# A change to a kernel

A Trainium2 kernel in Tile. Each change is traced through the code before it is run; then its result is given, and at the end why.

## The kernel

This version passes the check below. Parts that the changes do not touch are left out, as marked.

~~~python
from contextlib import ExitStack
import concourse.bass as bass
import concourse.tile as tile
from concourse import bass_isa, mybir
from concourse._compat import with_exitstack
from concourse.masks import make_identity
F32 = mybir.dt.float32
F32R = mybir.dt.float32r
BF16 = mybir.dt.bfloat16
U8 = mybir.dt.uint8
AF = mybir.ActivationFunctionType
ALU = mybir.AluOpType
AX = mybir.AxisListType
PSUM = bass.MemoryType.PSUM
P = 128
BN_EPS = 1e-6
LN_EPS = 1e-5
NEG_BIG = -9000000000000000.0
TINY = 1e-30
(G_ENC, B_ENC, MB_ENC, MG_ENC, MBETA_ENC, MB_DEC, MG_DEC, MBETA_DEC, Q_B, K_B) = range(10)
NPRM = 10
@with_exitstack
# ... lines 23 to 47 left out
):
    nc = tc.nc
    N, F = x.shape
    H = w0.shape[1]
    C = F // P
    NT = (N + P - 1) // P
    NFULL = N // P
    BLOCKS = [(i * P, min(P, N - i * P)) for i in range(NT)]
    BANK = 512
    const = ctx.enter_context(tc.tile_pool(name="const", bufs=1))
    big = ctx.enter_context(tc.tile_pool(name="big", bufs=1))
    small = ctx.enter_context(tc.tile_pool(name="small", bufs=4))
    ident = const.tile([P, P], F32, name="ident")
    make_identity(nc, ident)
    prm_sb = const.tile([P, NPRM, C], F32, name="prm_sb")
    nc.sync.dma_start(prm_sb, prm)
    rdeg = const.tile([P, NT], F32, name="rdeg")
    def rows_tile(name):
        return big.tile([P, NT, F], F32, tag="rows", name=name)
    def load_weight(pool, w, name):
        t = pool.tile([P, C, F], F32, tag=name, name=name)
        nc.sync.dma_start(t, w.rearrange("(c p) o -> p c o", p=P))
        return t
    def load_row(pool, v, name):
        t = pool.tile([P, F], F32, tag=name, name=name)
        nc.sync.dma_start(t, v.partition_broadcast(P))
        return t
    def inv_std(dst, var, eps):
        nc.vector.tensor_scalar(dst, var, eps, None, ALU.add)
        nc.scalar.activation(dst, dst, AF.Sqrt)
        nc.vector.reciprocal(dst, dst)
    def layer_norm(dst, y, n):
        st = small.tile([P, 6], F32, tag="ln_st", name="ln_st")
        nc.vector.bn_stats(st[:n], y)
        mv = small.tile([P, 2], F32, tag="ln_mv", name="ln_mv")
        nc.vector.bn_aggr(mv[:n], st[:n])
        rstd = small.tile([P, 1], F32, tag="ln_rstd", name="ln_rstd")
        inv_std(rstd[:n], mv[:n, 1:2], LN_EPS)
        nc.vector.tensor_scalar(dst, y, mv[:n, 0:1], rstd[:n], ALU.subtract, ALU.mult)
    def project_rows(ps, xt, w, n):
        for c in range(C):
            nc.tensor.matmul(ps[:n], xt[:, c, :n], w[:, c, :], start=(c == 0), stop=(c == C - 1))
    NHALF, HB, HP = 2, 3, 2
    HW = 2 * ((N + 3) // 4)
    assert HW <= HB * BANK and NT * P - N < P
    HSPAN = [(k * HW, min(HW, N - k * HW)) for k in range(NHALF)]
    BW = 2 * ((HW + 2 * HB - 1) // (2 * HB))
    HCH = [[(q * BW, min(BW, w - q * BW)) for q in range(HB)] for _, w in HSPAN]
    CHUNKS = [(h0 + q0, w) for (h0, _), ch in zip(HSPAN, HCH) for q0, w in ch]
    NCH = len(CHUNKS)
    SQ = 4
    SW = 2 * ((HW + 2 * SQ - 1) // (2 * SQ))
    SCH = [[(q * SW, min(SW, w - q * SW)) for q in range(SQ)] for _, w in HSPAN]
    BIG, GUARD = 1.0e30, 1.0 + 2.0**-21
    ALONE = 6
    KEPT = [(5, 13, 21), (3, 9, 15, 21)]
    zeros = const.tile([P, NT, NHALF], F32, name="zeros")
    nc.vector.memset(zeros, 0.0)
    dram = ctx.enter_context(tc.tile_pool(name="dram", bufs=1, space=bass.MemoryType.DRAM))
    adj_d = dram.tile([N, N], F32, name="adj_d")
    feats = ExitStack()
    pf = feats.enter_context(tc.tile_pool(name="feat", bufs=1))
    with ExitStack() as l0:
        p0 = l0.enter_context(tc.tile_pool(name="l0", bufs=1))
        kept_d = {
            (hf, p, jt): dram.tile([P, HP, HW], F32, name=f"kept_{hf}_{p}_{jt}")
# ... lines 114 to 118 left out
        f1_d = dram.tile([H, N], F32, name="f1_d")
        SR = SQ * SW // 17
        assert SR <= P and SR * 17 == SQ * SW
        sum_d = dram.tile([H, NHALF, SQ, SW], F32, name="sum_d")
        rs_d = dram.tile([H, NHALF, SQ, SW], F32, name="rs_d")
        def feat_tile(name):
            return pf.tile([P, C, N], F32, tag="feat", name=name)
        ones32 = p0.tile([P, 32], F32, name="ones32")
        nc.vector.memset(ones32, 1.0)
        f2h = p0.tile([P, NT, H], F32, name="f2h")
        bm1 = p0.tile([P, C], F32, name="bm1")
        nc.vector.tensor_scalar(bm1, prm_sb[:, MB_DEC, :], 1.0, None, ALU.subtract)
        w0T_sb = p0.tile([P, H, P], F32, name="w0T_sb")
# ... lines 132 to 134 left out
        def load_mlp(w, name):
            t = p0.tile([P, C, F], F32, tag="mlp_w", name=name)
            nc.sync.dma_start(t, w.rearrange("(c p) o -> p c o", p=P))
            return t
        def project(att, psum):
            held = p0.tile([P, C, F], F32, tag="mlp_w", name="held").rearrange("p c f -> p (c f)")
            w0x = held[:, : H * (P + 2)].rearrange("p (h e) -> p h e", h=H)
            nc.sync.dma_start(w0x[:, :, :P], w0)
            v12 = att.tile([P, H, 2], F32, tag="v12", name="v12", bufs=1)
# ... lines 144 to 147 left out
            pv = psum.tile([P, H, 2], F32, tag="psm0", name="pv")
# ... lines 149 to 155 left out
            f1b = att.tile([P, HP, HW], F32, tag="f1b", name="f1b")
            for k in range(HP):
                for q, (q0, w) in enumerate(HCH[0]):
                    pf = psum.tile([P, HP, BANK], F32, tag=f"po{q}", name="pf")[:, k, :]
# ... lines 160 to 164 left out
            for ci, (c0, w) in enumerate(CHUNKS):
                pf = psum.tile([P, BANK], F32, tag=f"psm{ci % 2}", name="pf")
# ... lines 167 to 174 left out
                f1c = att.tile([P, BW], F32, tag="rs", name="f1c")
                nc.vector.tensor_copy(f1c[:, :w], pf[:, :w])
                nc.gpsimd.dma_start(f1_d[:, c0 : c0 + w], f1c[0 : 32 * H : 32, :w])
            for jt, (j0, n) in enumerate(BLOCKS):
                pxw = psum.tile([P, H // HP, BANK], F32, tag=f"po{jt % HB}", name="pxw")
# ... lines 180 to 201 left out
        def spread_sums(att, hf, p):
            w = HSPAN[hf][1]
            t = att.tile([P, HP, HW], F32, tag="rb", name="rb", bufs=1)
# ... lines 205 to 216 left out
        def attention_pass(values, first, att, psum, finish, f1b=None):
            def count(hf, jt, att, a=None):
                h0, w = HSPAN[hf]
                j0, n = BLOCKS[jt]
                if a is None:
                    a = att.tile([P, HW], F32, tag="a", name="a", bufs=3)
                    nc.sync.dma_start(a[:n, :w], adj_d[j0 : j0 + n, h0 : h0 + w])
                z = att.tile([P, HW], U8, tag="z", name="z", bufs=1)
# ... lines 225 to 233 left out
            def form(hf, p, jt, att, prepare, f1b, tv):
                h0, w = HSPAN[hf]
                j0, n = BLOCKS[jt]
                a = att.tile([P, HW], F32, tag="a", name="a", bufs=4 if first else 3)
                src = adjT if prepare else adj_d
                nc.sync.dma_start(a[:n, :w], src[j0 : j0 + n, h0 : h0 + w])
                if prepare:
                    z = att.tile([P, HW], F32, tag="z", name="z", bufs=1)
# ... lines 242 to 260 left out
            for hf, (h0, w) in enumerate(HSPAN):
                for p in range(H // HP):
                    prepare = first and p == 0
                    if f1b is None or not prepare or hf > 0:
                        f1b = att.tile([P, HP, HW], F32, tag="f1b", name="f1b", bufs=2)
# ... lines 266 to 270 left out
                    both = [
                        psum.tile([P, HP, BANK], F32, tag=f"po{q}", name="po", bufs=1)
# ... lines 273 to 276 left out
                    if first:
                        sums = [
                            psum.tile([P, BANK], F32, tag=f"psm{k}", name="psm", bufs=1)
# ... lines 280 to 282 left out
                    for jt, (j0, n) in enumerate(BLOCKS):
                        t = att.tile([P, HP, HW], F32, tag="t", name="t", bufs=4)
# ... lines 285 to 326 left out
        def elu(pool, ps, w, bias=None, less=-1.0, dst=None):
            r = pool.tile([P, BW], F32, tag="elu_r", name="elu_r", bufs=4)[:, :w]
            m = pool.tile([P, BW], F32, tag="elu_m", name="elu_m", bufs=2)[:, :w]
            if bias is None:
                nc.scalar.activation(m, ps, AF.Exp)
            else:
                nc.scalar.activation(m, ps, AF.Exp, bias=bias)
            nc.vector.tensor_scalar(r, ps, less, -1.0, ALU.add, ALU.max)
            dst = r if dst is None else dst
            nc.vector.scalar_tensor_tensor(dst, m, 1.0, r, ALU.min, ALU.add)
            return dst
        def stats_tile(name, k):
            return p0.tile([P, C, k, 6], F32, tag=name, name=name)
        def batch_scale(stats, gamma, name):
            mv = pf.tile([P, C, 2], F32, name=f"{name}_mv")
            for c in range(C):
                nc.vector.bn_aggr(mv[:, c, :], stats[:, c].rearrange("p k s -> p (k s)"))
            scale = pf.tile([P, C], F32, name=f"{name}_scale")
            inv_std(scale, mv[:, :, 1], BN_EPS)
            nc.vector.tensor_tensor(scale, scale, prm_sb[:, gamma, :], ALU.mult)
            return scale, mv[:, :, 0]
        def batch_shift(scale, mean, beta, name):
            shift = pf.tile([P, C], F32, name=f"{name}_shift")
            nc.vector.tensor_tensor(shift, mean, scale, ALU.mult)
            nc.vector.tensor_tensor(shift, prm_sb[:, beta, :], shift, ALU.subtract)
            return shift
        def small_product(ps, w, v):
            for o in range(C):
                for c in range(C):
                    nc.tensor.matmul(
                        ps[:, o : o + 1],
                        w[:, c, o * P : (o + 1) * P],
                        v[:, c : c + 1],
                        start=(c == 0),
                        stop=(c == C - 1),
                    )
            return ps
        stats = stats_tile("stats_a", SQ * NHALF)
        bias = p0.tile([P, 2, C], F32, name="enc_bias")
        with (
            tc.tile_pool(name="att_a", bufs=2) as att,
            tc.tile_pool(name="ps_a", bufs=1, space=PSUM) as psum,
        ):
# ... lines 370 to 372 left out
            def keep(hf, p, po, sums):
# ... lines 374 to 376 left out
                elif hf == 0 and p == 1:
                    ps = psum.tile([P, HP, BANK], F32, tag="po0", name="ps_beta")[:, 0, :C]
# ... lines 379 to 387 left out
                sm = [att.tile([P, BW], F32, tag="rs", name="sm") for _ in range(HP)]
                if not final:
# ... lines 390 to 396 left out
                    few = att.tile([SR, HP, 17], F32, tag="few", name="few", bufs=1)
# ... lines 398 to 412 left out
                sel = att.tile([P, HW], F32, tag="a", name="sel", bufs=4)
# ... lines 414 to 418 left out
                for k in range(HP):
# ... lines 420 to 423 left out
                    for r, (q0, qw) in enumerate(SCH[hf]):
                        pb = psum.tile(
# ... lines 426 to 439 left out
        with (
            tc.tile_pool(name="att_c", bufs=1) as att,
            tc.tile_pool(name="ps_c", bufs=1, space=PSUM) as psum,
        ):
# ... lines 444 to 456 left out
            for ci, (c0, w) in enumerate(CHUNKS):
                pss = []
                for o in range(C):
                    if o % HP == 0:
                        slot = (C * ci + o) // HP % HB
                        pair = psum.tile([P, HP, BANK], F32, tag=f"po{slot}", name="ps_mlp")
# ... lines 463 to 472 left out
                    if ci == 0 and o == 0:
                        pm = small_product(
                            psum.tile([P, C], F32, tag="misc", name="ps_mean", bufs=2),
                            enc_w,
                            mean1,
                        )
                        nc.vector.tensor_tensor(bias[:, 0, :], bias[:, 0, :], pm, ALU.subtract)
                        nc.vector.tensor_scalar(
                            bias[:, 1, :], bias[:, 0, :], 1.0, None, ALU.subtract
                        )
                for o in range(C):
                    dst = ft[:, o, c0 : c0 + w]
                    r = elu(
                        att, pss[o][:, :w], w, bias[:, 0, o : o + 1], bias[:, 1, o : o + 1]
                    )
                    nc.vector.scalar_tensor_tensor(
                        dst, dst, scale1[:, o : o + 1], r, ALU.mult, ALU.add
                    )
                    nc.vector.bn_stats(stats[:, o, ci, :], dst)
                while turned < NT and sum(BLOCKS[turned]) <= c0 + w:
                    j0, n = BLOCKS[turned]
                    tp = psum.tile([P, C, P], F32, tag="misc", name="tp_emb", bufs=2)
                    for c in range(C):
                        nc.tensor.transpose(tp[:n, c, :], ft[:, c, j0 : j0 + n], ident)
                    nc.scalar.copy(emb[:n, turned, :], tp[:n].rearrange("p c d -> p (c d)"))
                    turned += 1
            scale2, mean2 = batch_scale(stats, MG_ENC, "bn2")
# ... lines 500 to 504 left out
            def decode(hf, p, po, rb):
                h0, w = HSPAN[hf]
                if p == 0:
                    linked = att.tile([P, HW], BF16, tag="linked", name="linked")
# ... lines 509 to 514 left out
                for k in range(HP):
                    h = HP * p + k
                    for q, (q0, qw) in enumerate(HCH[hf]):
                        nc.vector.scalar_tensor_tensor(
                            t[:, h, q0 : q0 + qw],
                            po[HB * k + q][:, :qw],
                            scale2[:, h : h + 1],
                            rb[:, k, q0 : q0 + qw],
                            ALU.mult,
                            ALU.mult,
                        )
                for k in range(HP):
                    h = HP * p + k
                    for q, (q0, qw) in enumerate(HCH[hf]):
                        y = t[:, h, q0 : q0 + qw]
                        nc.vector.scalar_tensor_tensor(
                            y, y, shift2[:, h : h + 1], linked[:, q0 : q0 + qw], ALU.add, ALU.mult
                        )
                        ps = psum.tile([P, BANK], F32, tag="misc", name="ps_y", bufs=2)
                        nc.tensor.matmul(
                            ps[:, :qw], w0T_sb[:, h, :], y, start=True, stop=True
                        )
                        elu(att, ps[:, :qw], qw, dst=y)
                if p + 1 < H // HP:
                    return
                for q, (q0, qw) in enumerate(HCH[hf]):
                    rs = []
                    for o in range(C):
                        ps = psum.tile([P, BANK], F32, tag="misc", name="ps_dec", bufs=2)
                        for c in range(C):
                            nc.tensor.matmul(
                                ps[:, :qw],
                                dec_w[:, c, o * P : (o + 1) * P],
# ... lines 548 to 560 left out
                    for o in range(C):
                        dst = t[:, o, q0 : q0 + qw]
                        nc.vector.tensor_tensor(dst, dst, rs[o], ALU.add)
                        nc.vector.bn_stats(stats[:, o, HB * hf + q, :], dst)
            attention_pass(emb, False, att, psum, decode)
        dsum = small.tile([P, NT], F32, tag="dsum", name="dsum")
        nc.vector.tensor_reduce(dsum, zeros, AX.X, ALU.add)
        nc.vector.tensor_scalar(dsum, dsum, -1.0, float(N), ALU.mult, ALU.add)
        nc.vector.reciprocal(rdeg, dsum)
        xs = rows_tile("xs")
        for it, (i0, n) in enumerate(BLOCKS):
            nc.sync.dma_start(xs[:n, it, :], x[i0 : i0 + n, :])
        scale3, mean3 = batch_scale(stats, MG_DEC, "bn3")
        shift3 = batch_shift(scale3, mean3, MBETA_DEC, "bn3")
    with (
        tc.tile_pool(name="l1", bufs=1) as p1,
        tc.tile_pool(name="l1ps", bufs=2, space=PSUM) as psum,
    ):
        hid_hi = p1.tile([P, NT, F], F32R, name="hid_hi")
        hid_lo = p1.tile([P, NT, F], F32R, name="hid_lo")
# ... lines 581 to 583 left out
        with tc.tile_pool(name="l1a", bufs=1) as pre:
# ... lines 585 to 587 left out
            for c0, w in CHUNKS:
                for c in range(C):
                    cols = ot[:, c, c0 : c0 + w]
                    by, plus = scale3[:, c : c + 1], shift3[:, c : c + 1]
                    if c % 2:
                        nc.scalar.activation(cols, cols, AF.Identity, bias=plus, scale=by)
                    else:
                        nc.vector.tensor_scalar(cols, cols, by, plus, ALU.mult, ALU.add)
                while turned < NT and sum(BLOCKS[turned]) <= c0 + w:
                    it = turned
                    i0, n = BLOCKS[it]
                    xr = xs[:n, it, :]
                    tp = psum.tile([P, C, P], F32, tag="po0", name="tp_out")
                    for c in range(C):
                        nc.tensor.transpose(tp[:n, c, :], ot[:, c, i0 : i0 + n], ident)
                    nc.vector.tensor_tensor(
                        xr, tp[:n].rearrange("p c d -> p (c d)"), xr, ALU.add
                    )
                    layer_norm(xr, xr, n)
                    tp = psum.tile([P, C, P], F32, tag="tp", name="tp")
                    for c in range(C):
                        nc.tensor.transpose(
                            tp[:, c, :n], xs[:n, it, c * P : (c + 1) * P], ident[:n, :n]
                        )
                    xt = pre.tile([P, C, P], F32, tag="xt", name="xt", bufs=2)
                    nc.scalar.copy(xt[:, :, :n], tp[:, :, :n])
                    ps = psum.tile([P, F], F32, tag="po1", name="ps_hid")
                    project_rows(ps, xt, w1_sb, n)
                    full = pre.tile([P, F], F32, tag="full", name="full", bufs=2)
                    nc.vector.tensor_tensor(full[:n], ps[:n], b1_sb[:n], ALU.add)
                    nc.vector.tensor_copy(hid_hi[:n, it, :], full[:n])
                    nc.vector.tensor_tensor(
                        hid_lo[:n, it, :],
                        full[:n],
                        hid_hi[:n, it, :].bitcast(F32),
                        ALU.subtract,
                    )
                    turned += 1
        with tc.tile_pool(name="l1w", bufs=2) as work:
            G = 4
            for g in range(0, NT, G):
                group = range(g, min(g + G, NT))
                c0 = g * P
                w = min(N, c0 + G * P) - c0
                pos = {
                    it: psum.tile([P, F], F32, tag=f"po{it - g}", name="ps_nb", bufs=1 + (it - g < 2))
                    for it in group
                }
                for jt, (j0, m) in enumerate(BLOCKS):
                    raw = work.tile([P, G * P], F32, tag="raw", name="raw", bufs=5)
                    a = work.tile([P, G * P], F32R, tag="at", name="at", bufs=3)
                    if m < P or w < len(group) * P:
                        nc.vector.memset(raw[:, : len(group) * P], 0.0)
                    nc.sync.dma_start(raw[:m, :w], adjT[j0 : j0 + m, c0 : c0 + w])
                    nc.vector.tensor_scalar(
                        a[:, : len(group) * P], raw[:, : len(group) * P], 0.0, None, ALU.not_equal
                    )
                    for it in group:
                        at = a[:, (it - g) * P : (it - g + 1) * P]
                        for k, half in enumerate((hid_hi, hid_lo)):
                            nc.tensor.matmul(
                                pos[it],
                                at,
                                half[:, jt, :],
                                start=(jt == 0 and k == 0),
                                stop=(jt == NT - 1 and k == 1),
                            )
                for it in group:
                    n = BLOCKS[it][1]
                    y = work.tile([P, F], F32, tag="y", name="y1")
                    nc.vector.scalar_tensor_tensor(
                        y[:n], pos[it][:n], rdeg[:n, it : it + 1], xs[:n, it, :], ALU.mult, ALU.add
                    )
                    layer_norm(xs[:n, it, :], y[:n], n)
    feats.close()
    featp = ctx.enter_context(tc.tile_pool(name="featp", bufs=1))
    lonely = NT % 3 == 1
    GROUPS = [list(range(g, min(g + 3, NT))) for g in range(0, NT - lonely, 3)]
    if lonely:
        GROUPS[-1].append(NT - 1)
    GSPAN = [(g[0] * P, sum(BLOCKS[it][1] for it in g)) for g in GROUPS]
    GW = max(w for _, w in GSPAN)
    GB = max(len(g) for g in GROUPS)
    ones = const.tile([P, P], F32, name="ones")
    nc.vector.memset(ones, 1.0)
    def key_tile(name):
        return featp.tile([P, C, N], F32, tag="keys", name=name)
    def transpose_block(psum, dst, it):
        n = BLOCKS[it][1]
        tp = psum.tile([P, C, P], F32, tag="tp", name="tp")
        for c in range(C):
            nc.tensor.transpose(
                tp[:, c, :n], xs[:n, it, c * P : (c + 1) * P], ident[:n, :n]
            )
        nc.vector.tensor_copy(dst, tp[:, :, :n])
    def project_wide(psum, w, xt, width, put):
        for o in range(C):
            ps = psum.tile([P, BANK], F32, tag="tp", name="ps_wide")
            for c in range(C):
                nc.tensor.matmul(
                    ps[:, :width],
                    w[:, c, o * P : (o + 1) * P],
                    xt(c),
                    start=(c == 0),
                    stop=(c == C - 1),
                )
            put(o, ps[:, :width])
    def softmax_layer(keys, values, query, score, weigh, finish, after=None):
        AHEAD = 3
        with (
            tc.tile_pool(name="att", bufs=2) as att,
            tc.tile_pool(name="att_ps", bufs=2, space=PSUM) as psum,
        ):
            def load_a(gi, jt):
                c0, w = GSPAN[gi]
                j0, m = BLOCKS[jt]
                a = att.tile([P, GW], F32, tag="a", name="a_cols", bufs=5)
                nc.sync.dma_start(a[:m, :w], adjT[j0 : j0 + m, c0 : c0 + w])
                return a
            def one_score(st, jt):
                c0, w = GSPAN[st["gi"]]
                j0, m = BLOCKS[jt]
                a = load_a(st["gi"], jt)
                ps = psum.tile([P, BANK], F32, tag="ps_s", name="ps_s")
                for c in range(C):
                    nc.tensor.matmul(
                        ps[:m, :w],
                        keys[:, c, j0 : j0 + m],
                        st["q"][:, c, :],
                        start=(c == 0),
                        stop=(c == C - 1),
                    )
                e = att.tile([P, GW], F32, tag="e", name="e", bufs=NT + AHEAD + 2)
                score(att, e[:m, :w], ps[:m, :w], a[:m, :w], m, w)
                st["e"].append(e)
                if jt == 1:
                    st["mx"] = att.tile([P, GW], F32, tag="mx", name="mx")
                    nc.vector.tensor_tensor(
                        st["mx"][:, :w], st["e"][0][:, :w], e[:, :w], ALU.max
                    )
                elif jt > 1:
                    mx = st["mx"][:m, :w]
                    nc.vector.tensor_tensor(mx, mx, e[:m, :w], ALU.max)
            def spread_max(st):
                gi = st["gi"]
                c0, w = GSPAN[gi]
                k = len(GROUPS[gi])
                tp = psum.tile([P, C, P], F32, tag="tp", name="tp_mx")
                nm = small.tile([P, GB], F32, tag="nm", name="nm")
                dg = att.tile([P, GB, P], F32, tag="dg", name="dg", bufs=1)
                for b, it in enumerate(GROUPS[gi]):
                    n = BLOCKS[it][1]
                    nc.tensor.transpose(
                        tp[:n, b, :], st["mx"][:, b * P : b * P + n], ident
                    )
                    nc.vector.tensor_reduce(
                        nm[:n, b : b + 1], tp[:n, b, :], AX.X, ALU.max, negate=True
                    )
                    nc.vector.tensor_scalar(
                        dg[:n, b, :n], ident[:n, :n], nm[:n, b : b + 1], None, ALU.mult
                    )
                pb = psum.tile([P, BANK], F32, tag="tp", name="pb")
                full = sum(BLOCKS[it][1] == P for it in GROUPS[gi])
                nc.tensor.matmul(
                    pb[:, : full * P],
                    ones,
                    dg[:, :full, :].rearrange("p b i -> p (b i)"),
                    start=True,
                    stop=True,
                )
                for b in range(full, k):
                    n = BLOCKS[GROUPS[gi][b]][1]
                    nc.tensor.matmul(
                        pb[:, b * P : b * P + n], ones[:n], dg[:n, b, :n], start=True, stop=True
                    )
                st["nmax"] = att.tile([P, GW], F32, tag="nmax", name="nmax")
                nc.scalar.copy(st["nmax"][:, :w], pb[:, :w])
            def one_sum(st, jt):
                gi = st["gi"]
                c0, w = GSPAN[gi]
                j0, m = BLOCKS[jt]
                e = st["e"][jt][:m, :w]
                nc.vector.tensor_tensor(e, e, st["nmax"][:m, :w], ALU.add)
                nc.scalar.activation(e, e, AF.Exp)
                if jt == 0:
                    st["acc"] = att.tile([P, GW], F32, tag="acc", name="acc")
                    nc.vector.tensor_copy(st["acc"][:, :w], e)
                    st["po"] = [
                        psum.tile([P, F], F32, tag=f"po{b}", name="po", bufs=1)
                        for b in range(C if after is not None else len(GROUPS[gi]))
                    ]
                else:
                    acc = st["acc"][:m, :w]
                    nc.vector.tensor_tensor(acc, acc, e, ALU.add)
                if weigh:
                    weigh(e, load_a(gi, jt)[:m, :w])
                if after is not None:
                    for f in range(C):
                        nc.tensor.matmul(
                            st["po"][f][:, :w],
                            values[:m, jt, f * P : (f + 1) * P],
                            e,
                            start=(jt == 0),
                            stop=(jt == NT - 1),
                        )
                    return
                for b, it in enumerate(GROUPS[gi]):
                    n = BLOCKS[it][1]
                    nc.tensor.matmul(
                        st["po"][b][:n],
                        e[:, b * P : b * P + n],
                        values[:m, jt, :],
                        start=(jt == 0),
                        stop=(jt == NT - 1),
                    )
            def end(st):
                gi = st["gi"]
                w = GSPAN[gi][1]
                if after is not None:
                    oT = att.tile([P, C, GW], F32, tag="oT", name="oT", bufs=1)
                    for f in range(C):
                        nc.scalar.copy(oT[:, f, :w], st["po"][f][:, :w])
                pr = psum.tile([P, BANK], F32, tag="tp", name="pr")
                for b, it in enumerate(GROUPS[gi]):
                    n = BLOCKS[it][1]
                    nc.tensor.matmul(
                        pr[:n, b : b + 1],
                        st["acc"][:, b * P : b * P + n],
                        ones[:, 0:1],
                        start=True,
                        stop=True,
                    )
                    rs = small.tile([P, 1], F32, tag="rs", name="rs")
                    nc.vector.reciprocal(rs[:n], pr[:n, b : b + 1])
                    if after is None:
                        finish(it, att, st["po"][b][:n], rs[:n])
                        continue
                    ps = psum.tile([P, F], F32, tag="tp", name="ps_o")
                    for c in range(C):
                        nc.tensor.matmul(
                            ps[:n],
                            oT[:, c, b * P : b * P + n],
                            after[:, c, :],
                            start=(c == 0),
                            stop=(c == C - 1),
                        )
                    finish(it, att, ps[:n], rs[:n])
            def begin(gi):
                return {"gi": gi, "e": [], "q": query(gi, att, psum)}
            now = begin(0)
            for jt in range(NT):
                one_score(now, jt)
            for gi in range(len(GROUPS)):
                last = gi + 1 == len(GROUPS)
                ahead = None if last else begin(gi + 1)
                for k in range(NT + AHEAD):
                    if not last and k < NT:
                        one_score(ahead, k)
                    if k == 0:
                        spread_max(now)
                    if k >= AHEAD:
                        one_sum(now, k - AHEAD)
                end(now)
                now = ahead
    hT = key_tile("hT")
    l2_values = ExitStack()
    store = l2_values.enter_context(tc.tile_pool(name="store", bufs=1))
    sup = store.tile([P, NT, F], F32, name="sup")
    natt = const.tile([P, NT], F32, name="natt")
    nc.vector.memset(natt, -3.0e38)
    with (
        tc.tile_pool(name="l2", bufs=1) as p2,
        tc.tile_pool(name="l2w", bufs=2) as work,
        tc.tile_pool(name="l2ps", bufs=4, space=PSUM) as psum,
    ):
        ew_sb = load_weight(p2, edge_w, "ew_sb")
        w2_sb = load_weight(p2, w2, "w2_sb")
        nw_sb = load_row(p2, node_w, "nw_sb")
        for gi, group in enumerate(GROUPS):
            c0, w = GSPAN[gi]
            xt = work.tile([P, C, GW], F32, tag="xt", name="xt_g")
            for b, it in enumerate(group):
                n = BLOCKS[it][1]
                transpose_block(psum, xt[:, :, b * P : b * P + n], it)
            project_wide(
# ... lines 873 to 875 left out
                w,
                lambda o, ps: nc.scalar.copy(hT[:, o, c0 : c0 + w], ps),
            )
            for b, it in enumerate(group):
                n = BLOCKS[it][1]
                ps = psum.tile([P, F], F32, tag="pr", name="ps_sup")
                for c in range(C):
                    nc.tensor.matmul(
                        ps[:n],
                        xt[:, c, b * P : b * P + n],
# ... lines 886 to 888 left out
                    )
                nc.scalar.copy(sup[:n, it, :], ps[:n])
                xn = work.tile([P, F], F32, tag="xn", name="xn")
                nc.vector.scalar_tensor_tensor(
# ... lines 893 to 895 left out
                    nw_sb[:n],
                    ALU.mult,
                    ALU.mult,
                    accum_out=natt[:n, it : it + 1],
                )
        m1 = small.tile([P, 1], F32, tag="m1", name="m1")
        nc.vector.tensor_reduce(m1, natt, AX.X, ALU.max)
        m2 = small.tile([P, 1], F32, tag="m2", name="m2")
        nc.gpsimd.partition_all_reduce(m2, m1, P, bass_isa.ReduceOp.max)
        nc.vector.tensor_scalar(m2, m2, -1.0, None, ALU.mult)
        s1 = small.tile([P, 1], F32, tag="s1", name="s1")
        nc.scalar.activation(natt, natt, AF.Exp, bias=m2, accum_out=s1)
        s2 = small.tile([P, 1], F32, tag="s2", name="s2")
        nc.gpsimd.partition_all_reduce(s2, s1, P, bass_isa.ReduceOp.add)
        nc.vector.reciprocal(s2, s2)
        nc.vector.tensor_scalar(natt, natt, s2, None, ALU.mult)
    with tc.tile_pool(name="l2c", bufs=1) as p2:
        b2_sb = load_row(p2, b2, "b2_sb")
        def masked(att, e, ps, a, m, w):
            neg = att.tile([P, GW], F32, tag="neg", name="neg")
            nc.vector.tensor_scalar(neg[:m, :w], a, 0.0, NEG_BIG, ALU.is_le, ALU.mult)
            nc.vector.tensor_tensor(e, ps, neg[:m, :w], ALU.add)
        def times_adj(e, a):
            nc.vector.tensor_tensor(e, e, a, ALU.mult)
        def finish2(it, att, po, rs):
            n = BLOCKS[it][1]
            y = att.tile([P, F], F32, tag="y", name="y2")
            nc.gpsimd.tensor_tensor(y[:n], xs[:n, it, :], b2_sb[:n], ALU.add)
            nc.vector.tensor_tensor(rs, rs, natt[:n, it : it + 1], ALU.mult)
            nc.vector.scalar_tensor_tensor(y[:n], po, rs, y[:n], ALU.mult, ALU.add)
            layer_norm(xs[:n, it, :], y[:n], n)
        softmax_layer(
            hT,
            sup,
            lambda gi, att, psum: hT[:, :, GSPAN[gi][0] : GSPAN[gi][0] + GSPAN[gi][1]],
            masked,
            times_adj,
            finish2,
        )
    l2_values.close()
    xT3 = key_tile("xT3")
    with tc.tile_pool(name="l3c", bufs=1) as p3:
        qscale = float(1.0 / F**0.5)
        mqk = p3.tile([P, C, F], F32, name="mqk")
        uq = p3.tile([P, C], F32, name="uq")
        wv_sb = load_weight(p3, wv, "wv_sb")
        bv_sb = load_row(p3, bv, "bv_sb")
        with (
            tc.tile_pool(name="l3", bufs=1) as p3a,
            tc.tile_pool(name="l3ps", bufs=2, space=PSUM) as psum,
        ):
            wts = []
            for w, name in ((wq, "wq"), (wk, "wk")):
                raw = load_weight(p3a, w, f"{name}_sb")
                wt = p3a.tile([P, C, F], F32, name=f"{name}T")
                for o in range(C):
                    tp = psum.tile([P, C, P], F32, tag="tp", name="tp_w")
                    for c in range(C):
                        nc.tensor.transpose(tp[:, c, :], raw[:, c, o * P : (o + 1) * P], ident)
                    nc.scalar.copy(wt[:, o, :], tp.rearrange("p c d -> p (c d)"))
                wts.append(wt)
            wqT, wkT = wts
            for c in range(C):
                ps = psum.tile([P, F], F32, tag="tp", name="ps_m")
                for o in range(C):
                    nc.tensor.matmul(
                        ps,
                        wqT[:, o, c * P : (c + 1) * P],
# ... lines 964 to 966 left out
                    )
                nc.vector.tensor_scalar(mqk[:, c, :], ps, qscale, None, ALU.mult)
            pu = psum.tile([P, F], F32, tag="tp", name="ps_u")
            for c in range(C):
                for o in range(C):
                    nc.tensor.matmul(
                        pu[:, c : c + 1],
                        wkT[:, o, c * P : (c + 1) * P],
# ... lines 975 to 977 left out
                    )
            nc.vector.tensor_scalar(uq, pu[:, :C], qscale, None, ALU.mult)
            for it, (i0, n) in enumerate(BLOCKS):
                transpose_block(psum, xT3[:, :, i0 : i0 + n], it)
        def query(gi, att, psum):
            c0, w = GSPAN[gi]
            q = att.tile([P, C, GW], F32, tag="q", name="q")
            project_wide(
                psum,
                mqk,
                lambda c: xT3[:, c, c0 : c0 + w],
                w,
                lambda o, ps: nc.scalar.activation(
                    q[:, o, :w], ps, AF.Identity, bias=uq[:, o : o + 1]
                ),
            )
            return q[:, :, :w]
        def biased(att, e, ps, a, m, w):
            nc.vector.scalar_tensor_tensor(e, a, 2.0, ps, ALU.mult, ALU.add)
        def finish3(it, att, po, rs):
            i0, n = BLOCKS[it]
            y = att.tile([P, F], F32, tag="y", name="y3")
            nc.gpsimd.tensor_tensor(y[:n], xs[:n, it, :], bv_sb[:n], ALU.add)
            nc.vector.scalar_tensor_tensor(y[:n], po, rs, y[:n], ALU.mult, ALU.add)
            layer_norm(y[:n], y[:n], n)
            nc.gpsimd.dma_start(out[i0 : i0 + n, :], y[:n])
        softmax_layer(xT3, xs, query, biased, None, finish3, after=wv_sb)
def _laid_out(i):
    import numpy as np
    def cols(v):
        return np.asarray(v).reshape(4, 128).T
    prm = [
        "L0_gnn_enc_bn_gamma",
# ... lines 1011 to 1020 left out
    w0, v = np.asarray(i["L0_gnn_W"]), np.asarray(i["L0_gnn_V"])
    return {
        "x": i["x"],
        "xT": np.asarray(i["x"]).T,
# ... lines 1025 to 1044 left out
def kernel(**inputs):
    import numpy as np
    import concourse.bacc as bacc
    from concourse.bass_utils import run_bass_kernel_spmd
    nc = bacc.Bacc("TRN2", target_bir_lowering=False, num_devices=1)
    arrays, args = {}, []
    for name, a in _laid_out(inputs).items():
        a = np.ascontiguousarray(a)
        arrays[f"in_{name}_dram"] = a
        args.append(
            nc.dram_tensor(
                f"in_{name}_dram", a.shape, mybir.dt.from_np(a.dtype), kind="ExternalInput"
            ).ap()
        )
    args.append(
        nc.dram_tensor("out_0_dram", inputs["x"].shape, F32, kind="ExternalOutput").ap()
# ... lines 1061 to 1063 left out
    r = run_bass_kernel_spmd(nc, [arrays], core_ids=[0])
    return r.results[0]["out_0_dram"]
~~~

## The check

Each version is built for the chip and then run in the instruction-level simulator with its race detector on. The run must end, and the outputs must be finite and agree with the reference within bounds. A version can fail by a data race, a semaphore race, a deadlock, NaN or inf, wrong values, a read of memory that it has not written, or a refusal by the build. The simulator fills memory that was never written with NaN and refuses most reads of bytes that still belong to an earlier tile. Tile gives a tile its slot at its first write; tiles of one tag take their slots in the order in which the code first writes them, while other ready work may be reordered; a deadlock over slots is found when the kernel is built. The race detector takes semaphore waits and drains, with what follows from them, as order. Queue order serves between TensorE's matmuls and transposes, except in the row-tile case below; on another engine it does not order a compute instruction's write after an earlier compute instruction's read, whatever the distance. It also counts as data races, when nothing orders them, two engines on one PSUM bank and 32-partition quadrant, reads included; two matmuls from different row tiles of one tiling mode into one bank and quadrant; and two Pool instructions in which different Q7 cores both read or both write the same 16 partitions, the cores being counted from each operand's start partition. A wait on an engine's compute instruction covers its earlier compute instructions. Most reads of SBUF or PSUM bytes last written under another tensor's name are refused, padding included.

## Change 1, to the kernel above

~~~diff
--- before.py
+++ after.py
@@ -661,8 +661,9 @@
                     layer_norm(xs[:n, it, :], y[:n], n)
     feats.close()
     featp = ctx.enter_context(tc.tile_pool(name="featp", bufs=1))
-    lonely = NT % 3 == 1
-    GROUPS = [list(range(g, min(g + 3, NT))) for g in range(0, NT - lonely, 3)]
+    GROUP = 3
+    lonely = NT % GROUP == 1
+    GROUPS = [list(range(g, min(g + GROUP, NT))) for g in range(0, NT - lonely, GROUP)]
     if lonely:
         GROUPS[-1].append(NT - 1)
     GSPAN = [(g[0] * P, sum(BLOCKS[it][1] for it in g)) for g in GROUPS]
@@ -692,8 +693,22 @@
                     stop=(c == C - 1),
                 )
             put(o, ps[:, :width])
-    def softmax_layer(keys, values, query, score, weigh, finish, after=None):
+    def softmax_layer(keys, values, query, score, weigh, finish, after=None, mirror=False):
         AHEAD = 3
+        HOME = {it: gi for gi, group in enumerate(GROUPS) for it in group}
+        def key_order(gi):
+            if not mirror:
+                return list(range(NT))
+            early = [jt for jt in range(NT) if HOME[jt] < gi]
+            late = [jt for jt in range(NT) if HOME[jt] >= gi]
+            place = {jt: (k + 0.5) / len(early) for k, jt in enumerate(early)}
+            place |= {jt: (k + 0.5) / len(late) for k, jt in enumerate(late)}
+            return sorted(place, key=place.get)
+        kept = {
+            (g, gi): dram.tile([GSPAN[gi][1], GSPAN[g][1]], F32, name=f"scores_{g}_{gi}")
+            for gi in range(len(GROUPS) if mirror else 0)
+            for g in range(gi)
+        }
         with (
             tc.tile_pool(name="att", bufs=2) as att,
             tc.tile_pool(name="att_ps", bufs=2, space=PSUM) as psum,
@@ -704,28 +719,56 @@
                 a = att.tile([P, GW], F32, tag="a", name="a_cols", bufs=5)
                 nc.sync.dma_start(a[:m, :w], adjT[j0 : j0 + m, c0 : c0 + w])
                 return a
-            def one_score(st, jt):
-                c0, w = GSPAN[st["gi"]]
+            def load_kept(gi, jt):
+                g = HOME[jt]
+                src = kept[g, gi][:, j_in(jt)]
+                s = att.tile([P, GB, P], F32, tag="sm", name="s_kept", bufs=4)
+                full = sum(BLOCKS[it][1] == P for it in GROUPS[gi])
+                nc.sync.dma_start(
+                    s[:, :full, :], src[: full * P].rearrange("(b p) j -> p b j", p=P)
+                )
+                for b in range(full, len(GROUPS[gi])):
+                    n = BLOCKS[GROUPS[gi][b]][1]
+                    nc.sync.dma_start(s[:n, b, :], src[b * P : b * P + n])
+                return s
+            def j_in(jt):
+                b = jt - GROUPS[HOME[jt]][0]
+                return slice(b * P, b * P + BLOCKS[jt][1])
+            def one_score(st, k):
+                gi, jt = st["gi"], st["order"][k]
+                c0, w = GSPAN[gi]
                 j0, m = BLOCKS[jt]
-                a = load_a(st["gi"], jt)
+                a = load_a(gi, jt)
                 ps = psum.tile([P, BANK], F32, tag="ps_s", name="ps_s")
-                for c in range(C):
-                    nc.tensor.matmul(
-                        ps[:m, :w],
-                        keys[:, c, j0 : j0 + m],
-                        st["q"][:, c, :],
-                        start=(c == 0),
-                        stop=(c == C - 1),
-                    )
+                if mirror and HOME[jt] < gi:
+                    s = load_kept(gi, jt)
+                    for b, it in enumerate(GROUPS[gi]):
+                        n = BLOCKS[it][1]
+                        nc.tensor.transpose(
+                            ps[:, b * P : b * P + n], s[:n, b, :], ident[:n, :n]
+                        )
+                else:
+                    for c in range(C):
+                        nc.tensor.matmul(
+                            ps[:m, :w],
+                            keys[:, c, j0 : j0 + m],
+                            st["q"][:, c, :],
+                            start=(c == 0),
+                            stop=(c == C - 1),
+                        )
+                if mirror and HOME[jt] > gi:
+                    s = att.tile([P, GROUP * P], F32, tag="sraw", name="s_raw", bufs=3)
+                    nc.scalar.copy(s[:m, :w], ps[:m, :w])
+                    nc.gpsimd.dma_start(kept[gi, HOME[jt]][j_in(jt), :], s[:m, :w])
                 e = att.tile([P, GW], F32, tag="e", name="e", bufs=NT + AHEAD + 2)
-                score(att, e[:m, :w], ps[:m, :w], a[:m, :w], m, w)
+                score(e[:m, :w], ps[:m, :w], a[:m, :w])
                 st["e"].append(e)
-                if jt == 1:
+                if k == 1:
                     st["mx"] = att.tile([P, GW], F32, tag="mx", name="mx")
                     nc.vector.tensor_tensor(
                         st["mx"][:, :w], st["e"][0][:, :w], e[:, :w], ALU.max
                     )
-                elif jt > 1:
+                elif k > 1:
                     mx = st["mx"][:m, :w]
                     nc.vector.tensor_tensor(mx, mx, e[:m, :w], ALU.max)
             def spread_max(st):
@@ -762,14 +805,14 @@
                     )
                 st["nmax"] = att.tile([P, GW], F32, tag="nmax", name="nmax")
                 nc.scalar.copy(st["nmax"][:, :w], pb[:, :w])
-            def one_sum(st, jt):
-                gi = st["gi"]
+            def one_sum(st, k):
+                gi, jt = st["gi"], st["order"][k]
                 c0, w = GSPAN[gi]
                 j0, m = BLOCKS[jt]
-                e = st["e"][jt][:m, :w]
+                e = st["e"][k][:m, :w]
                 nc.vector.tensor_tensor(e, e, st["nmax"][:m, :w], ALU.add)
                 nc.scalar.activation(e, e, AF.Exp)
-                if jt == 0:
+                if k == 0:
                     st["acc"] = att.tile([P, GW], F32, tag="acc", name="acc")
                     nc.vector.tensor_copy(st["acc"][:, :w], e)
                     st["po"] = [
@@ -787,8 +830,8 @@
                             st["po"][f][:, :w],
                             values[:m, jt, f * P : (f + 1) * P],
                             e,
-                            start=(jt == 0),
-                            stop=(jt == NT - 1),
+                            start=(k == 0),
+                            stop=(k == NT - 1),
                         )
                     return
                 for b, it in enumerate(GROUPS[gi]):
@@ -797,8 +840,8 @@
                         st["po"][b][:n],
                         e[:, b * P : b * P + n],
                         values[:m, jt, :],
-                        start=(jt == 0),
-                        stop=(jt == NT - 1),
+                        start=(k == 0),
+                        stop=(k == NT - 1),
                     )
             def end(st):
                 gi = st["gi"]
@@ -833,10 +876,12 @@
                         )
                     finish(it, att, ps[:n], rs[:n])
             def begin(gi):
-                return {"gi": gi, "e": [], "q": query(gi, att, psum)}
+                return {
+                    "gi": gi, "e": [], "q": query(gi, att, psum), "order": key_order(gi)
+                }
             now = begin(0)
-            for jt in range(NT):
-                one_score(now, jt)
+            for k in range(NT):
+                one_score(now, k)
             for gi in range(len(GROUPS)):
                 last = gi + 1 == len(GROUPS)
                 ahead = None if last else begin(gi + 1)
@@ -911,10 +956,11 @@
         nc.vector.tensor_scalar(natt, natt, s2, None, ALU.mult)
     with tc.tile_pool(name="l2c", bufs=1) as p2:
         b2_sb = load_row(p2, b2, "b2_sb")
-        def masked(att, e, ps, a, m, w):
-            neg = att.tile([P, GW], F32, tag="neg", name="neg")
-            nc.vector.tensor_scalar(neg[:m, :w], a, 0.0, NEG_BIG, ALU.is_le, ALU.mult)
-            nc.vector.tensor_tensor(e, ps, neg[:m, :w], ALU.add)
+        neg_big = p2.tile([P, 1], F32, name="neg_big")
+        nc.vector.memset(neg_big, NEG_BIG)
+        def masked(e, ps, a):
+            nc.scalar.activation(a, a, AF.Identity, bias=neg_big[: a.shape[0]], scale=1.0e38)
+            nc.vector.scalar_tensor_tensor(e, a, NEG_BIG, ps, ALU.max, ALU.min)
         def times_adj(e, a):
             nc.vector.tensor_tensor(e, e, a, ALU.mult)
         def finish2(it, att, po, rs):
@@ -931,6 +977,7 @@
             masked,
             times_adj,
             finish2,
+            mirror=True,
         )
     l2_values.close()
     xT3 = key_tile("xT3")
@@ -992,7 +1039,7 @@
                 ),
             )
             return q[:, :, :w]
-        def biased(att, e, ps, a, m, w):
+        def biased(e, ps, a):
             nc.vector.scalar_tensor_tensor(e, a, 2.0, ps, ALU.mult, ALU.add)
         def finish3(it, att, po, rs):
             i0, n = BLOCKS[it]
~~~

### Trace

1. The diff, hunk by hunk.
 - `GROUP = 3` names the literal. `GROUPS` keeps the same formula.
 - `softmax_layer` gains `mirror`, `HOME`, `key_order` and DRAM tiles `scores_{g}_{gi}`.
 - `load_kept` adds SBUF tag `sm` (4 slots) and sync-queue loads.
 - `one_score` goes by `order[k]`. It fills `ps_s` by transposes for earlier groups, and otherwise by matmuls. For later groups it copies into tag `sraw` (3 slots) and stores through `nc.gpsimd.dma_start`.
 - `one_sum` uses `order[k]`, `st["e"][k]`, and start/stop flags on `k`.
 - `begin` adds `order`; the first loop is renamed.
 - `masked` loses tag `neg`, gains `neg_big`, and writes `a` in place. `biased` changes signature.
 - `mirror=True` is passed for layer 2 only.

2. Sizes. `KEPT` names block 21, so NT is likely at least 22. `SR * 17 == SQ * SW` with SW even makes `SQ * SW` a multiple of 136. The value 1360 gives N of about 2706 to 2720 and NT = 22. The next value, 1496, needs N near 2980. The `lonely` code and 21 as the last kept block suit N = 2708, which is used below: last block 20 rows, HW = 1354, SW = 340, SR = 80. `f1c[0 : 32 * H : 32]` bounds H at 4, `p == 1` exists, and `scale2[:, h]` ties H to C, so C = 4 and F = 512. `GROUPS` has six groups of 3 and a last of [18, 19, 20, 21]. Hence GW = 404 and GB = 4.

3. Does `key_order` put the short block where full partitions are read? `k == 0` copies `e` into `acc[:, :w]`, and `k == 1` reads all partitions of two `e` tiles.
 - gi = 0: `early` is empty, its comprehension divides nothing, and the order is 0..21.
 - gi = 1: late places are 0.026, 0.079, 0.132 and early ones start at 0.167, so the order begins 3, 4, 5, 0. Block 21 is last.
 - gi = 3: nine early, thirteen late; the first two are 9 (0.038) and 0 (0.056).
 - gi = 6: early places are 0.028, 0.083, 0.139 and late ones 0.125, 0.375, 0.625, 0.875. The order begins 0, 1, 18, 2, and block 21 comes at position 19.
 Both places always get 128-row blocks. Later uses slice `[:m]`.

4. Is a middle matmul with K = 20 harmful? In group 6 block 21 adds 20 rows between full blocks. `start=(k == 0)` and `stop=(k == NT - 1)` follow the new order, so exactly one first matmul opens each bank. Both operands start at partition 0, so no second row tile is involved.

5. Do stored and loaded scores match? For g = 0 and jt = 3, `kept[0, 1][0:128, :]` receives rows of keys and 384 columns of queries. Group 1 with jt = 0 reads columns 0:128, all 384 rows, as `p b j`. The transpose of `s[:n, b, :]` gives 128 keys by n queries. Keys and query are both `hT`, so the product is symmetric. Last pair: `kept[5, 6]` is [404, 384]; rows 384:404 come from m = 20, and the load takes three full blocks and then `src[384:404]`. `sraw` is 384 wide, and only groups 0 to 5 store, all of width 384. Every loaded byte has a writer under its own name.

6. Can a load run ahead of its store? Group g's scores are all issued before `begin(g + 1)`. The store goes out on gpsimd and the load on sync; the Trainium skill's DMA page says queues do not order such a pair and a completion wait is needed. The tiles come from the Tile pool `dram`, as `adj_d` does, so the write and read are a tracked dependency with a generated wait.

7. PSUM. A `ps_s` tile is one bank; the transposes fill columns 0:128, 128:256, 256:384 and 384:404, which do not overlap, and nothing accumulates. Tags `ps_s` and `tp` take 2 banks each and `po0` to `po3` one each: 8 banks. ScalarE's `nc.scalar.copy` and VectorE's `masked` both read one `ps_s` bank. Tile serializes two engines on one bank.

8. Is `masked` right? For a = 0 the bias gives -9e15, the max keeps it, and the min with `ps` gives -9e15. For a = 1 it is about 1e38, so `ps` survives. A negative a is clamped to NEG_BIG. `neg_big` is set by memset under its own name. `times_adj` loads a fresh `a`, so the in-place write does not reach it. Adjacency values above about 3.4 would overflow to inf before the min; the inputs are not shown.

9. Slots for `e`: at step k of the lookahead, 22 + k + 1 tiles have been allocated and k - 3 are already summed, so 26 of the 27 slots are live. `sm` and `sraw` tiles are each consumed inside their own `one_score`. No circular hold appears.

10. SBUF space during layer 2, per partition in bytes. Growth is not small here: `sm` is 4 × 128 × 4 × 4 = 8192 and `sraw` is 384 × 4 × 3 = 4608, against the removed `neg` of 1616 × 2 = 3232. Live pools:
 - `big` with `xs`: 22 × 512 × 4 = 45056.
 - `featp` with `hT`: 4 × 2708 × 4 = 43328.
 - `store` with `sup`: 45056, open until `l2_values.close()`.
 - `e`: 1616 × 27 = 43632.
 Subtotal 177072.
 - `a`: 1616 × 5 = 8080; `mx`, `nmax`, `acc`: 9696; `dg`: 2048; `y`: 4096; `b2_sb`: 2048.
 Subtotal 203040.
 - `sm` and `sraw`: 12800, which gives 215840.
 - `const` is about 1.5 KB and `small` about 1.5 KB, so the total is near 218900 before padding.

11. Against the limit. The Trainium skill gives 224 KiB active per partition less 16 KiB of DMA-descriptor scratch, about 208 KiB or 212992 bytes. The old layer 2 totals about 209300, inside by some 3.6 KB. The new one exceeds by about 5.9 KB, and by 2.8 KB even without `const` and `small`. Can any term be absent? `sup` is read as `values`, `hT` as keys, `xs` by `finish2`, and all `att` tags are used in layer 2. `feats`, `l2`, `l2w` and `p1` are closed already. Layer 3 drops `sup` and stays near 197 KB. The excess therefore stands if the scratch is reserved in full.

12. Weighing. Order, indices, masks, DRAM dependencies, banks and slots all close. The remaining fault is layer 2's SBUF sum, met when the kernel is built and independent of schedule. The uncertainty is the exact usable size and the inferred N. The forecast is a refusal by the build for lack of SBUF space.

Verdict before the run: the build refuses it (chance of passing: 35 in 100).

### Result

The version was refused by the build.

~~~text
ValueError: Not enough space for pool "att" with 79.0625 kb per partition, max_allocated=0 in MemoryType.SB. There was 72.46875 kb per partition left
  Pool allocated at kernel.py:713
  line 1110, in kernel: gnn_stack_kernel(tc, *args)
~~~

## Trying a fix

Steps 10 and 11 found it. Pool "att" wants 79.0625 KB against 72.46875 left, so 6752 bytes must go. Tags `sm` (8192) and `sraw` (4608), only partly offset by the removed `neg`, set it off. Slot counts can give this without dropping `mirror`.

~~~diff
--- before.py
+++ after.py
@@ -717,5 +717,5 @@
                 c0, w = GSPAN[gi]
                 j0, m = BLOCKS[jt]
-                a = att.tile([P, GW], F32, tag="a", name="a_cols", bufs=5)
+                a = att.tile([P, GW], F32, tag="a", name="a_cols", bufs=4)
                 nc.sync.dma_start(a[:m, :w], adjT[j0 : j0 + m, c0 : c0 + w])
                 return a
@@ -723,5 +723,5 @@
                 g = HOME[jt]
                 src = kept[g, gi][:, j_in(jt)]
-                s = att.tile([P, GB, P], F32, tag="sm", name="s_kept", bufs=4)
+                s = att.tile([P, GB, P], F32, tag="sm", name="s_kept", bufs=2)
                 full = sum(BLOCKS[it][1] == P for it in GROUPS[gi])
                 nc.sync.dma_start(
@@ -758,5 +758,5 @@
                         )
                 if mirror and HOME[jt] > gi:
-                    s = att.tile([P, GROUP * P], F32, tag="sraw", name="s_raw", bufs=3)
+                    s = att.tile([P, GROUP * P], F32, tag="sraw", name="s_raw", bufs=2)
                     nc.scalar.copy(s[:m, :w], ps[:m, :w])
                     nc.gpsimd.dma_start(kept[gi, HOME[jt]][j_in(jt), :], s[:m, :w])
~~~

With `GW` rows of 1616 bytes padded to 1632, the slots sum to exactly 79.0625 KB. The patch frees 4096 + 1536 + 1632 = 7264 bytes and leaves 512. Each shortened tag is filled and consumed within one call or its immediate `weigh`, needing only earlier work, so fewer slots should close no cycle. Layer 3 has more room. The main risk is a second fault in the mirrored scores, hidden until now by the refusal; the trace found none. Chance of passing: 85 in 100.

The patched version passed the check.

The run confirms that 7264 freed bytes let the build accept the kernel, and that the mirrored scores then pass the check; the patched version was not run on a chip. The patch cures the fault and keeps all of `mirror`. It gives up buffering: two kept-score loads in flight instead of four, two `sraw` slots and four for `a`. No hunk was tested alone. An `e` slot could replace the `a` slot, since step 9 counts 26 of 27 live.

## Why change 1 failed

The deciding rule is that a pool must fit in what the pools still open leave in each partition. It comes from the message; the sizes come from the code. Before the change the same tags with `neg` took 71424 bytes, and without `neg_big` 2816 would have been to spare. That margin protected these lines.

On a chip. The build refuses this version, so no program exists and nothing reaches a chip.

The trace in hindsight. Steps 10 and 11 decided it: `xs`, `hT` and `sup` stay live beside `e`.

Step 11 is off mainly because it adds up tiles before rounding: the 38 `GW` slots alone add 608 bytes, and `neg_big` was left out. "exceeds by about 5.9 KB" should be 6752 bytes, and "inside by some 3.6 KB" should be 2816.

The message makes the exact usable size unnecessary, since it gives what was left for `att`. It bears out the inferred N without fixing it: the pool size comes out exactly with any `GW` from 401 to 408, because all of these round to 1632 bytes.

Step 8's overflow doubt did not matter to the check: the patched version keeps `scale=1.0e38` and passes. Step 6's ordering rested on pool tracking; the patched version keeps those lines and passes with the race detector on. Steps 2 and 10 took N from constants, with the inputs unseen.

To carry over. When a change adds tags, slots or wider tiles to a pool, add up that pool and every pool still open in bytes, with each slot rounded up as the allocator does, and compare the growth with the spare room of the passing version.
